# A change to a kernel

A Trainium2 kernel in Tile. Each change is traced through the code before it is run; then its result is given, and at the end why.

## The inputs

From the reference program:

~~~python
kernel_name = 'mk_sandwich_d1_jaxref_r4_4ece8e'
~~~

The reference program's inputs, by name, type and shape:

~~~text
L0_attn_x: float32 [16, 512, 256]
L0_attn_in_proj_w: float32 [1288, 256]
L0_attn_conv_w: float32 [768, 4]
L0_attn_conv_b: float32 [768]
L0_attn_dt_bias: float32 [8]
L0_attn_A_log: float32 [8]
L0_attn_D: float32 [8]
L0_attn_norm_w: float32 [512]
L0_attn_out_proj_w: float32 [256, 512]
L0_ffn_W1: float32 [1024, 256]
L0_ffn_b1: float32 [1024]
L0_ffn_W2: float32 [256, 1024]
L0_ffn_b2: float32 [256]
~~~

## The kernel

This version passes the check below.

~~~python
from contextlib import ExitStack
import concourse.bass as bass
import concourse.tile as tile
from concourse import mybir
from concourse.masks import make_identity
from concourse._compat import with_exitstack
F32 = mybir.dt.float32
BF16 = mybir.dt.bfloat16
AF = mybir.ActivationFunctionType
ALU = mybir.AluOpType
AX = mybir.AxisListType
PSUM = bass.MemoryType.PSUM
P = 128
L = 512
NC = L // P
DM = 256
DI = 512
NST = 128
NH = 8
HD = 64
CONV = DI + 2 * NST
NCV = CONV // P
DPROJ = 2 * DI + 2 * NST + NH
NJ = DI // P
FF = 1024
NF = FF // P
EPS = 1e-5
ATANH = [
    0.12144778747160243, 0.10715370454912052, 0.14308298362334984, 0.1999944417776,
    0.333333377501784,
]
@with_exitstack
def mamba_ffn_kernel(
    ctx: ExitStack,
    tc: tile.TileContext,
    x: bass.AP,
    w_in: bass.AP,
    conv_w: bass.AP,
    conv_b: bass.AP,
    dt_bias: bass.AP,
    a_log: bass.AP,
    d_skip: bass.AP,
    norm_w: bass.AP,
    w_out: bass.AP,
    w1: bass.AP,
    b1: bass.AP,
    w2: bass.AP,
    b2: bass.AP,
    out: bass.AP,
):
    nc = tc.nc
    NB = x.shape[0]
    const = ctx.enter_context(tc.tile_pool(name="const", bufs=1))
    io = ctx.enter_context(tc.tile_pool(name="io", bufs=3))
    sa = ctx.enter_context(tc.tile_pool(name="sa", bufs=2))
    three = ctx.enter_context(tc.tile_pool(name="three", bufs=3))
    one = ctx.enter_context(tc.tile_pool(name="one", bufs=1))
    big = ctx.enter_context(tc.tile_pool(name="big", bufs=5))
    sb = ctx.enter_context(tc.tile_pool(name="sb", bufs=2))
    small = ctx.enter_context(tc.tile_pool(name="small", bufs=3))
    dram = ctx.enter_context(tc.tile_pool(name="dram", bufs=2, space=bass.MemoryType.DRAM))
    ps_a = ctx.enter_context(tc.tile_pool(name="ps_a", bufs=4, space=PSUM))
    ps_tr = ctx.enter_context(tc.tile_pool(name="ps_tr", bufs=2, space=PSUM))
    ps_c = ctx.enter_context(tc.tile_pool(name="ps_c", bufs=2, space=PSUM))
    xin = {}
    def load_x(b):
        xt = io.tile([P, NC, DM], F32, tag="xin", name=f"xin_{b}")
        nc.sync.dma_start(xt, x[b].rearrange("(c p) d -> p c d", p=P))
        xin[b] = xt
    load_x(0)
    ident = const.tile([P, P], F32)
    make_identity(nc, ident)
    ones = const.tile([P, P], F32)
    nc.gpsimd.memset(ones, 1.0)
    incl = const.tile([P, P], F32)
    nc.gpsimd.affine_select(
        out=incl, in_=ones, compare_op=ALU.is_ge, fill=0.0, base=0,
        pattern=[[1, P]], channel_multiplier=-1,
    )
    after = const.tile([P, P], F32)
    nc.gpsimd.affine_select(
        out=after, in_=ones, compare_op=ALU.is_gt, fill=0.0, base=0,
        pattern=[[-1, P]], channel_multiplier=1,
    )
    mhalf = const.tile([P, NC], F32)
    nc.gpsimd.memset(mhalf, -0.5)
    win_sb = const.tile([P, 2, DI + CONV], F32)
    win_v = w_in.rearrange("(k p) n -> p k n", p=P)
    nc.sync.dma_start(win_sb[:, :, DI:], win_v[:, :, DI : DI + CONV])
    cw_sb = const.tile([P, NCV, 4], F32)
    nc.scalar.dma_start(cw_sb, conv_w)
    cb_sb = const.tile([P, NCV], F32)
    nc.scalar.dma_start(cb_sb, conv_b)
    wdt_sb = const.tile([P, 2, 32], F32)
    nc.gpsimd.memset(wdt_sb, 0.0)
    nc.sync.dma_start(wdt_sb[:, :, 0:NH], win_v[:, :, DI + CONV :])
    load_x(1)
    nc.sync.dma_start(win_sb[:, :, 0:DI], win_v[:, :, 0:DI])
    load_x(2)
    dtb = const.tile([P, NH], F32)
    nc.scalar.dma_start(dtb, dt_bias.partition_broadcast(P))
    alog = const.tile([P, NH], F32)
    nc.scalar.dma_start(alog, a_log.partition_broadcast(P))
    dsk = const.tile([P, NJ], F32)
    for q in range(2):
        nc.scalar.dma_start(
            dsk[q * HD : (q + 1) * HD, :],
            d_skip.rearrange("(j q) -> q j", q=2)[q].partition_broadcast(HD),
        )
    nw_sb = const.tile([P, DI // P], F32)
    nc.scalar.dma_start(nw_sb, norm_w)
    b1_sb = const.tile([P, NF], F32)
    nc.scalar.dma_start(b1_sb, b1)
    b2_sb = const.tile([P, DM], F32)
    nc.scalar.dma_start(b2_sb, b2.partition_broadcast(P))
    wo_sb = const.tile([P, DI // P, DM], F32)
    nc.sync.dma_start(wo_sb, w_out.rearrange("(k p) n -> p k n", p=P))
    w1_in = one.tile([P, NF, L], F32, tag="hT", name="w1_in")
    w1_sb = w1_in[:, 0 : 2 * FF // L, :].rearrange("p f t -> p (f t)").rearrange(
        "p (k n) -> p k n", k=2
    )
    nc.sync.dma_start(w1_sb, w1.rearrange("(k p) n -> p k n", p=P))
    w1_bf = const.tile([P, 2, FF], BF16)
    w2_sb = const.tile([P, NF, DM], F32)
    nc.sync.dma_start(w2_sb, w2.rearrange("(k p) n -> p k n", p=P))
    negA = const.tile([P, NH], F32)
    nc.scalar.activation(negA, alog, AF.Exp)
    nc.vector.tensor_scalar_mul(negA, negA, -1.0)
    x3p_0 = one.tile([P, 3, 2, L], BF16, tag="x3p", name="low_2")
    ternaries = {
        1: (w1_sb, w1_in[:, 4:8, :].rearrange("p f t -> p (f t)"), w1_bf),
        2: (w2_sb, x3p_0.rearrange("p j k t -> p (j k t)")[:, 0 : 4 * L], w2_sb),
    }
    halves = {}
    def scales(n):
        if n == 1:
            for k in range(DI // P):
                nc.scalar.activation(
                    wo_sb[:, k, :], wo_sb[:, k, :], AF.Copy, scale=nw_sb[:, k : k + 1]
                )
        w, low, _ = ternaries[n]
        part = small.tile([P, 1], F32, tag="tpart", name=f"tpart_{n}")
        flat = w.rearrange("p k n -> p (k n)")
        nc.scalar.activation(low, flat, AF.Abs, accum_out=part)
        yield 2.0
        tot = ps_tr.tile([P, 512], F32, tag="tr", name=f"ttot_{n}")
        nc.tensor.matmul(tot[:, 0:1], ones, part, start=True, stop=True)
        half = const.tile([P, 1], F32, name=f"thalf_{n}")
        nc.vector.tensor_scalar(half, tot[:, 0:1], 1.0 / (DM * FF), 1e-8, ALU.mult, ALU.max)
        nc.vector.tensor_scalar_mul(half, half, 0.5)
        nhalf = const.tile([P, 1], F32, name=f"tnhalf_{n}")
        nc.vector.tensor_scalar_mul(nhalf, half, -1.0)
        for j in range(4):
            at = slice(j * 512, (j + 1) * 512)
            nc.gpsimd.tensor_scalar(low[:, at], flat[:, at], nhalf, None, ALU.is_lt)
        halves[n] = half
        yield 1.0
    def ternary(n):
        w, low, dst = ternaries[n]
        flat, to = w.rearrange("p k n -> p (k n)"), dst.rearrange("p k n -> p (k n)")
        for j in range(4):
            at = slice(j * 512, (j + 1) * 512)
            nc.vector.scalar_tensor_tensor(
                to[:, at], flat[:, at], halves[n], low[:, at], ALU.is_gt, ALU.subtract
            )
            yield 1.0
    class Norm:
        def __init__(self, src, name):
            self.src = src
            self.st = small.tile([P, NC, 6], F32, tag="st", name=f"st_{name}")
            self.mv = small.tile([P, NC, 2], F32, tag="mv", name=f"mv_{name}")
            self.rs = small.tile([P, NC], F32, tag="rs", name=f"rs_{name}", bufs=4)
            self.off = small.tile([P, NC], F32, tag="off", name=f"off_{name}", bufs=6)
        def stats(self, *chunks):
            for c in chunks:
                nc.vector.bn_stats(self.st[:, c, :], self.src[:, c, :])
                nc.vector.bn_aggr(self.mv[:, c, :], self.st[:, c, :])
        def scale(self, lo, hi):
            rs = self.rs[:, lo:hi]
            nc.vector.tensor_scalar_add(rs, self.mv[:, lo:hi, 1], EPS)
            nc.gpsimd.tensor_tensor(rs, rs, mhalf[:, lo:hi], ALU.pow)
        def offset(self, lo, hi):
            nc.vector.tensor_scalar_mul(self.off[:, lo:hi], self.mv[:, lo:hi, 0], -1.0)
            self.scale(lo, hi)
            nc.gpsimd.tensor_tensor(
                self.off[:, lo:hi], self.off[:, lo:hi], self.rs[:, lo:hi], ALU.mult
            )
        def shift(self, lo, hi, more=None):
            self.scale(lo, hi)
            nc.gpsimd.tensor_tensor(
                self.off[:, lo:hi], self.mv[:, lo:hi, 0], self.rs[:, lo:hi], ALU.mult
            )
            if more is not None:
                nc.gpsimd.tensor_tensor(
                    self.off[:, lo:hi], self.off[:, lo:hi], more[:, lo:hi], ALU.add
                )
        def normal(self, dst, *chunks):
            for c in chunks:
                nc.scalar.activation(
                    dst[:, c, :], self.src[:, c, :], AF.Identity,
                    bias=self.off[:, c : c + 1], scale=self.rs[:, c : c + 1],
                )
        def apply(self, dst, *chunks):
            for c in chunks:
                nc.vector.tensor_scalar(
                    dst[:, c, :], self.src[:, c, :], self.rs[:, c : c + 1],
                    self.off[:, c : c + 1], ALU.mult, ALU.subtract,
                )
    def transposed(dst, src, name):
        for k in range(2):
            pt = ps_tr.tile([P, 512], F32, tag="tr", name=f"pt_{name}_{k}")
            for c in range(NC):
                nc.tensor.transpose(
                    pt[:, c * P : (c + 1) * P], src[:, c, k * P : (k + 1) * P], ident
                )
            nc.scalar.copy(dst[:, k, :], pt)
    def heads(t):
        return t.rearrange("p (h d) -> p h d", h=NH)
    def stage_a(b, kinds, lag=1):
        x1, x1T = normed.pop(b)
        xbc = sa.tile([P, NCV, L], F32, tag="xbc", name=f"xbc_{b}")
        zs = three.tile([P, NJ, L], F32, tag="zs", name=f"zs_{b}")
        dt = sa.tile([P, NC, NH], F32, tag="dt", name=f"dt_{b}")
        seqs[b] = dict(x1=x1, dt=dt, xbc=xbc, zs=zs)
        late = []
        def block(m):
            pm = ps_a.tile([P, L], F32, tag="a", name=f"pm_{b}_{m}")
            for k in range(2):
                nc.tensor.matmul(
                    pm, win_sb[:, k, DI + m * P : DI + (m + 1) * P], x1T[:, k, :],
                    start=(k == 0), stop=(k == 1),
                )
            cv = sb.tile([P, L], F32, tag="cv", name=f"cv_{b}_{m}", bufs=3)
            nc.scalar.activation(cv, pm, AF.Copy, scale=cw_sb[:, m, 3:4])
            for j in range(1, 4):
                nc.vector.scalar_tensor_tensor(
                    cv[:, j:], pm[:, 0 : L - j], cw_sb[:, m, 3 - j : 4 - j], cv[:, j:],
                    ALU.mult, ALU.add,
                )
            late.append(
                lambda: nc.scalar.activation(
                    xbc[:, m, :], cv, AF.Silu, bias=cb_sb[:, m : m + 1]
                )
            )
            if len(late) > lag:
                late.pop(0)()
        def z_block(j):
            pz = ps_a.tile([P, L], F32, tag="a", name=f"pz_{b}_{j}")
            for k in range(2):
                nc.tensor.matmul(
                    pz, win_sb[:, k, j * P : (j + 1) * P], x1T[:, k, :],
                    start=(k == 0), stop=(k == 1),
                )
            nc.scalar.activation(zs[:, j, :], pz, AF.Silu)
        def dt_rows():
            pq = ps_a.tile([P, L], F32, tag="a", name=f"pq_{b}")
            for k in range(2):
                for c in range(NC):
                    nc.tensor.matmul(
                        pq[32 * c : 32 * (c + 1), 0:P], wdt_sb[:, k, :],
                        x1T[:, k, c * P : (c + 1) * P], start=(k == 0), stop=(k == 1),
                    )
            rows = small.tile([P, P], F32, tag="dtr", name=f"dtr_{b}", bufs=1)
            nc.scalar.copy(rows, pq[:, 0:P])
            return rows
        def dt_turned(rows):
            pq = ps_a.tile([P, L], F32, tag="a", name=f"pqt_{b}")
            nc.tensor.transpose(pq[:, 0:P], rows, ident)
            nc.vector.tensor_tensor(
                dt, pq[:, 0:P].rearrange("p (c h) -> p c h", c=NC)[:, :, 0:NH],
                dtb.unsqueeze(1).to_broadcast([P, NC, NH]), ALU.add,
            )
            neg = small.tile([P, NC * NH], F32, tag="sp_n", name=f"sp_n_{b}", bufs=2)
            df = dt.rearrange("p c h -> p (c h)")
            nc.vector.scalar_tensor_tensor(neg, df, -1.0, df, ALU.mult, ALU.min)
            nc.vector.tensor_scalar_min(neg, neg, -1e-7)
            seqs[b]["neg"] = neg
        blocks, zs_left = list(range(NCV)), list(range(NJ))
        for kind in kinds:
            if kind == "b":
                block(blocks.pop(0))
                yield 1.72
            elif kind == "z":
                z_block(zs_left.pop(0))
                yield 1.72
            elif kind == "d":
                rows = dt_rows()
                yield 0.6
            else:
                dt_turned(rows)
                yield 0.3
        seqs[b].update(late=late, block=block)
    def stage_a5(b):
        seqs[b].pop("block")(NCV - 1)
        yield 1.72
    def stage_a6(b):
        for act in seqs[b].pop("late"):
            act()
        yield 0.1
    def stage_a1(b):
        late = seqs[b]["late"]
        while late:
            late.pop()()
        yield from stage_sil(b)
    def stage_sil(b):
        s = seqs[b]
        s["sil"] = small.tile([P, NC * NH], F32, tag="sp_s", name=f"sp_s_{b}", bufs=1)
        nc.scalar.activation(s["sil"], s["neg"], AF.Silu)
        yield 0.1
    def stage_a0(b):
        norm = Norm(xin[b], f"a{b}")
        norm.stats(0, 1)
        yield 0.2
        norm.stats(2, 3)
        norm.offset(0, NC)
        yield 0.4
        x1 = three.tile([P, NC, DM], F32, tag="x1", name=f"x1_{b}")
        norm.normal(x1, 0, 1, 2, 3)
        normed[b] = x1
        yield 0.4
    def stage_t0(b):
        x1 = normed[b]
        x1T = one.tile([P, 2, L], F32, tag="x1T", name=f"x1T_{b}")
        transposed(x1T, x1, f"a{b}")
        normed[b] = x1, x1T
        yield 0.9
    def stage_a2(b):
        W = NC * NH
        dt, neg, sil = seqs[b]["dt"], seqs[b].pop("neg"), seqs[b].pop("sil")
        df = dt.rearrange("p c h -> p (c h)")
        z = small.tile([P, W], F32, tag="sp_z", name=f"sp_z_{b}", bufs=1)
        nc.vector.scalar_tensor_tensor(z, neg, 2.0, sil, ALU.mult, ALU.subtract)
        nc.vector.reciprocal(z, z)
        nc.vector.tensor_mul(z, z, sil)
        e = small.tile([P, W], F32, tag="sp_e", name=f"sp_e_{b}", bufs=1)
        nc.vector.tensor_mul(e, z, z)
        yield 0.15
        acc = small.tile([P, W], F32, tag="sp_a", name=f"sp_a_{b}", bufs=1)
        nc.vector.tensor_scalar_mul(acc, e, ATANH[0])
        for k in ATANH[1:3]:
            nc.vector.scalar_tensor_tensor(acc, acc, k, e, ALU.add, ALU.mult)
        yield 0.15
        for k in ATANH[3:]:
            nc.vector.scalar_tensor_tensor(acc, acc, k, e, ALU.add, ALU.mult)
        yield 0.15
        nc.vector.scalar_tensor_tensor(acc, acc, 1.0, z, ALU.add, ALU.mult)
        nc.vector.tensor_scalar_max(df, df, 0.0)
        nc.vector.scalar_tensor_tensor(df, acc, 2.0, df, ALU.mult, ALU.add)
        a = small.tile([P, NC, NH], F32, tag="a", name=f"a_{b}")
        nc.vector.tensor_tensor(a, dt, negA.unsqueeze(1).to_broadcast([P, NC, NH]), ALU.mult)
        yield 0.25
        yield from sums_of(b, a)
    def sums_of(b, a):
        W = NC * NH
        af = a.rearrange("p c h -> p (c h)")
        pd = ps_tr.tile([P, 512], F32, tag="tr", name=f"pd_{b}")
        for i, tri in enumerate((after, ones)):
            nc.tensor.matmul(pd[:, i * W : (i + 1) * W], tri, af, start=True, stop=True)
        nc.tensor.matmul(pd[0:W, 2 * W : 2 * W + P], af, incl, start=True, stop=True)
        sums = small.tile([P, 2, W], F32, tag="sums", name=f"sums_{b}")
        pc = pd[0:W, 2 * W : 2 * W + P]
        cum = small.tile([W, P], F32, tag="cum", name=f"cum_{b}", bufs=1)
        nc.scalar.copy(cum, pc)
        nc.vector.tensor_copy(sums.rearrange("p i w -> p (i w)"), pd[:, 0 : 2 * W])
        raw = dram.tile([W, P], F32, tag="raw", name=f"raw_{b}")
        nc.sync.dma_start(raw, cum)
        seqs[b].update(sums=sums, cum=cum, raw=raw)
        yield 0.15
        turned = pd[:, 2 * W + P : 3 * W + P]
        nc.tensor.transpose(turned, cum, ident[0:W, 0:W])
        cums = small.tile([P, W], F32, tag="cums", name=f"cums_{b}", bufs=2)
        nc.vector.tensor_copy(cums, turned)
        seqs[b].update(cums=cums)
        yield 0.15
    def stage_b0(b):
        s = seqs[b]
        s["dec"] = small.tile([P, 2, NC, NH], F32, tag="dec", name=f"dec_{b}")
        nc.scalar.activation(
            s["dec"].rearrange("p i c h -> p (i c h)"), s["sums"].rearrange("p i w -> p (i w)"),
            AF.Exp,
        )
        ecum = small.tile([NC * NH, P], F32, tag="ecum", name=f"ecum_{b}", bufs=1)
        nc.scalar.activation(ecum, s.pop("cum"), AF.Exp)
        s["way"] = dram.tile([NC * NH, P], F32, tag="way", name=f"way_{b}")
        nc.sync.dma_start(s["way"], ecum)
        yield 0.1
    def stage_d(b):
        s = seqs[b]
        s["ct"] = one.tile([P, NC - 1, NH, P], F32, tag="ct", name=f"ct_{b}")
        nc.sync.dma_start(
            s["ct"].rearrange("p c h t -> p (c h t)"),
            s.pop("way")[NH:, :].rearrange("w t -> (w t)").partition_broadcast(P),
        )
        yield 0.1
    def stage_e(b):
        s = seqs[b]
        xbc, ct = s["xbc"], s["ct"]
        for c in range(1, NC):
            nc.gpsimd.tensor_tensor(
                ct[:, c - 1], ct[:, c - 1],
                xbc[:, 5, c * P : (c + 1) * P].unsqueeze(1).to_broadcast([P, NH, P]), ALU.mult,
            )
            yield 0.7 if c == 1 else 0.15
    def stage_r(b, *chunks):
        mts = seqs[b].setdefault("mts", [])
        for c in chunks:
            mt = big.tile([P, NH, P], F32, tag="mt", name=f"mt_{b}_{c}")
            nc.sync.dma_start(
                mt.rearrange("p h t -> p (h t)"),
                seqs[b]["raw"][c * NH : (c + 1) * NH, :].rearrange("h t -> (h t)")
                .partition_broadcast(P),
            )
            mts.append(mt)
            yield 0.1
    def stage_s_v(b, *chunks):
        s = seqs[b]
        for c in chunks:
            mt = s["mts"][c]
            for h in range(NH):
                nc.vector.tensor_scalar(
                    mt[:, h, :], mt[:, h, :], s["cums"][:, c * NH + h : c * NH + h + 1], 0.0,
                    ALU.subtract, ALU.min,
                )
                if h % 2 == 1:
                    yield 0.25
    def stage_s(b, *chunks):
        s = seqs[b]
        for c in chunks:
            mt = s["mts"][c]
            for h in range(NH):
                nc.scalar.activation(
                    mt[:, h, :], mt[:, h, :], AF.Relu,
                    bias=s["cums"][:, c * NH + h : c * NH + h + 1], scale=-1.0,
                )
                if h % 2 == 1:
                    yield 0.25
    def stage_b1(b, *chunks, sign=-1.0):
        for c in chunks:
            mt = seqs[b]["mts"][c]
            nc.scalar.activation(mt, mt, AF.Exp, scale=sign)
            yield 0.1
    def stage_b2(b):
        s = seqs[b]
        dt, xbc, zs, dec, mts = s["dt"], s["xbc"], s["zs"], s["dec"], s["mts"]
        ct = s["ct"]
        def over_d(t):
            return t.unsqueeze(2).to_broadcast([P, NH, HD])
        s["rms"] = small.tile([P, NC], F32, tag="rms", name=f"rms_{b}")
        sq = small.tile([P, NC, P], F32, tag="sq", name=f"sq_{b}", bufs=1)
        def squares(c, y):
            nc.scalar.activation(y, zs[:, :, c * P : (c + 1) * P], AF.Square)
            nc.gpsimd.tensor_tensor(y[:, 0:2, :], y[:, 0:2, :], y[:, 2:4, :], ALU.add)
            nc.gpsimd.tensor_tensor(sq[:, c, :], y[:, 0, :], y[:, 1, :], ALU.add)
        def root(lo, hi):
            pss = ps_tr.tile([P, 512], F32, tag="tr", name=f"pss_{b}_{lo}")
            for c in range(lo, hi):
                nc.tensor.matmul(
                    pss[:, c : c + 1], sq[:, c, :], ones[:, 0:1], start=True, stop=True
                )
            rms = s["rms"][:, lo:hi]
            nc.vector.tensor_scalar(rms, pss[:, lo:hi], 1.0 / DI, EPS, ALU.mult, ALU.add)
            nc.gpsimd.tensor_tensor(rms, rms, mhalf[:, lo:hi], ALU.pow)
        def prepare(c):
            n = f"{b}_{c}"
            tok = slice(c * P, (c + 1) * P)
            px = ps_a.tile([P, 512], F32, tag="a", name=f"px_{n}")
            for m in range(4):
                nc.tensor.transpose(px[:, m * P : (m + 1) * P], xbc[:, m, tok], ident)
            xdt = sb.tile([P, DI], F32, tag="xdt", name=f"xdt_{n}")
            nc.vector.tensor_tensor(heads(xdt), heads(px), over_d(dt[:, c, :]), ALU.mult)
            pg = ps_tr.tile([P, 512], F32, tag="tr", name=f"pg_{n}")
            nc.tensor.matmul(pg[:, 0:P], xbc[:, 4, tok], xbc[:, 5, tok], start=True, stop=True)
            nc.tensor.transpose(pg[:, P : 2 * P], xbc[:, 4, tok], ident)
            cbt = pg[:, 0:P]
            nc.vector.tensor_tensor(cbt, cbt, incl, ALU.mult)
            bT = xend = None
            if c < NC - 1:
                bT = sb.tile([P, P], F32, tag="bT", name=f"bT_{n}")
                nc.vector.tensor_copy(bT, pg[:, P : 2 * P])
                xend = sb.tile([P, DI], F32, tag="xend", name=f"xend_{n}")
                nc.gpsimd.tensor_tensor(
                    heads(xend), heads(xdt), over_d(dec[:, 0, c, :]), ALU.mult
                )
            nc.vector.tensor_tensor(
                mts[c], mts[c], cbt.unsqueeze(1).to_broadcast([P, NH, P]), ALU.mult
            )
            return xdt, bT, xend
        state = None
        ready = prepare(0)
        yield 0.8
        ready_1 = prepare(1)
        yield 0.8
        for c in range(NC):
            n = f"{b}_{c}"
            tok = slice(c * P, (c + 1) * P)
            xdt, bT, xend = ready
            if c < NC - 1:
                pst = ps_a.tile([P, DI], F32, tag="a", name=f"pst_{n}")
                nc.tensor.matmul(pst, bT, xend, start=True, stop=True)
                if c == 0:
                    nstate = sb.tile([P, DI], F32, tag="state", name=f"state_{n}")
                    nc.scalar.copy(nstate, pst)
                else:
                    nstate = decayed
                    nc.vector.tensor_tensor(nstate, pst, nstate, ALU.add)
                yield 0.9
            py = ps_a.tile([P, NJ, P], F32, tag="a", name=f"py_{n}")
            for j in range(NJ):
                for h in (2 * j, 2 * j + 1):
                    nc.tensor.matmul(
                        py[h % 2 * HD : (h % 2 + 1) * HD, j, :], xdt[:, h * HD : (h + 1) * HD],
                        mts[c][:, h, :], start=True, stop=(c == 0),
                    )
                if c == 0:
                    continue
                for h in (2 * j, 2 * j + 1):
                    nc.tensor.matmul(
                        py[h % 2 * HD : (h % 2 + 1) * HD, j, :], state[:, h * HD : (h + 1) * HD],
                        ct[:, c - 1, h, :], start=False, stop=True,
                    )
            if c + 1 < NC - 1:
                decayed = sb.tile([P, DI], F32, tag="state", name=f"state_{b}_{c + 1}")
                nc.gpsimd.tensor_tensor(
                    heads(decayed), heads(nstate), over_d(dec[:, 1, c + 1, :]), ALU.mult
                )
            y = sb.tile([P, NJ, P], F32, tag="yt", name=f"y_{n}")
            for j in range(NJ):
                nc.vector.scalar_tensor_tensor(
                    y[:, j, :], xbc[:, j, tok], dsk[:, j : j + 1], py[:, j, :],
                    ALU.mult, ALU.add,
                )
            nc.gpsimd.tensor_tensor(zs[:, :, tok], y, zs[:, :, tok], ALU.mult)
            yield 1.1 if c == 0 else 2.2
            ready = ready_1
            if c + 2 < NC:
                ready_1 = prepare(c + 2)
                yield 0.8
            if c == NC - 1:
                yield 0.5
            squares(c, y)
            state = nstate
        yield 0.9
        root(0, NC - 1)
        s.update(root=lambda: root(NC - 1, NC))
    def stage_c1(b):
        s = seqs[b]
        g, x1 = s["zs"], s["x1"]
        att = one.tile([P, NC, DM], F32, tag="att", name=f"att_{b}")
        rms = s["rms"]
        last = b == NB - 1
        if last:
            x2 = io.tile([P, NC, DM], F32, tag="xin", name=f"x2_{b}")
            rests = io.tile([P, NC, DM], F32, tag="xin", name=f"rests_{b}")
            rests = rests.rearrange("p c d -> p (c d)").rearrange("p (k t) -> p k t", k=2)
        else:
            x2 = one.tile([P, NC, DM], F32, tag="x2", name=f"x2_{b}")
        x3 = one.tile([P, NC, DM], F32, tag="att", name=f"x3_{b}")
        norm_c, norm_f = Norm(att, f"c{b}"), Norm(x2, f"f{b}")
        def second_stream(lo, hi):
            for c in range(lo, hi):
                nc.vector.scalar_tensor_tensor(
                    x2[:, c, :], att[:, c, :], norm_c.rs[:, c : c + 1], xin[b][:, c, :],
                    ALU.mult, ALU.add,
                )
                norm_f.stats(c)
            norm_f.offset(lo, hi)
        yield 0.05
        for c in range(NC):
            if last:
                po = ps_a.tile([P, L], F32, tag="a", name=f"po_{b}_{c}")
            else:
                po = ps_c.tile([P, L], F32, tag="c", name=f"po_{b}_{c}")
            for k in range(NJ):
                nc.tensor.matmul(
                    po[:, 0:DM], g[:, k, c * P : (c + 1) * P], wo_sb[:, k, :],
                    start=(k == 0), stop=(k == NJ - 1),
                )
            if c == 2:
                s.pop("root")()
            nc.vector.scalar_tensor_tensor(
                att[:, c, :], po[:, 0:DM], rms[:, c : c + 1], x1[:, c, :], ALU.mult, ALU.add
            )
            norm_c.stats(c)
            if c % 2 == 1:
                norm_c.shift(c - 1, c + 1)
            if c == 3:
                second_stream(0, 2)
                second_stream(2, 4)
                if b + 3 < NB:
                    load_x(b + 3)
            yield (0.1, 0.07, 0.01, 0.33)[c]
        norm_f.normal(x3, 0, 1, 2, 3)
        yield 0.22
        if not last:
            rests = one.tile([P, 2, L], F32, tag="o", name=f"rests_{b}")
        x3p = one.tile([P, 3, 2, L], BF16, tag="x3p", name=f"x3p_{b}")
        for k in range(2):
            pt = ps_tr.tile([P, 512], F32, tag="tr", name=f"pt_f{b}_{k}")
            for c in range(NC):
                nc.tensor.transpose(
                    pt[:, c * P : (c + 1) * P], x3[:, c, k * P : (k + 1) * P], ident
                )
            nc.scalar.copy(x3p[:, 0, k, :], pt)
            nc.vector.tensor_sub(rests[:, k, :], pt, x3p[:, 0, k, :])
        yield 0.12
        for k in range(2):
            nc.scalar.copy(x3p[:, 1, k, :], rests[:, k, :])
            nc.gpsimd.tensor_sub(x3p[:, 2, k, :], rests[:, k, :], x3p[:, 1, k, :])
        s.update(x2=x2, x3p=x3p, shift=norm_c.off)
    def stage_c2(b):
        s = seqs.pop(b)
        x2, x3p, shift = s["x2"], s["x3p"], s["shift"]
        hT = one.tile([P, NF, L], F32, tag="hT", name=f"hT_{b}")
        def passes(ph, f, lo, hi):
            for j in range(lo, hi):
                for k in range(2):
                    nc.tensor.matmul(
                        ph, w1_bf[:, k, f * P : (f + 1) * P], x3p[:, j, k, :],
                        start=(j == 0 and k == 0), stop=(j == 2 and k == 1),
                    )
        def bent(ph, f):
            nc.scalar.activation(hT[:, f, :], ph, AF.Gelu, bias=b1_sb[:, f : f + 1])
        phs = [ps_c.tile([P, L], F32, tag="c", name=f"ph_{b}_{f}") for f in range(2)]
        for f in range(2):
            passes(phs[f], f, 0, 2)
            yield 0.86
        for f in range(2):
            passes(phs[f], f, 2, 3)
            bent(phs[f], f)
            yield 0.44
        for f in range(2, NF):
            ph = ps_c.tile([P, L], F32, tag="c", name=f"ph_{b}_{f}")
            passes(ph, f, 0, 3)
            bent(ph, f)
            yield 1.3
        o = one.tile([P, NC, DM], F32, tag="o", name=f"o_{b}")
        norm_o = Norm(o, f"o{b}")
        def finish(lo, hi):
            norm_o.apply(o, *range(lo, hi))
            nc.gpsimd.tensor_tensor(o[:, lo:hi], o[:, lo:hi], x2[:, lo:hi], ALU.add)
            nc.sync.dma_start(
                out[b].rearrange("(c p) d -> p c d", p=P)[:, lo:hi], o[:, lo:hi]
            )
        for c in range(NC):
            pf = ps_c.tile([P, L], F32, tag="c", name=f"pf_{b}_{c}")
            for f in range(NF):
                nc.tensor.matmul(
                    pf[:, 0:DM], hT[:, f, c * P : (c + 1) * P], w2_sb[:, f, :],
                    start=(f == 0), stop=(f == NF - 1),
                )
                if f % 2 == 1 and f < NF - 1:
                    yield 0.86
            nc.vector.tensor_tensor(o[:, c, :], pf[:, 0:DM], b2_sb, ALU.add)
            norm_o.stats(c)
            if b == NB - 1:
                norm_o.shift(c, c + 1, shift)
                finish(c, c + 1)
                yield 0.86
                continue
            if c % 2 == 1:
                norm_o.shift(c - 1, c + 1, shift)
            if c == 2:
                finish(0, 2)
            yield 0.86
        if b < NB - 1:
            endings.append(lambda: finish(2, 4))
    def chain(*stages):
        for st in stages:
            yield from st
    def interleave(*streams):
        live = [[g, w, lo, hi, 0.0] for g, w, lo, hi in streams]
        while live:
            at = [lo + (hi - lo) * done / w for _, w, lo, hi, done in live]
            i = at.index(min(at))
            step = next(live[i][0], None)
            if step is None:
                live.pop(i)
            else:
                live[i][4] += step
    def ending():
        while endings:
            endings.pop()()
        yield 0.1
    seqs = {}
    normed = {}
    endings = []
    E_WORK = 1.0
    A0_WORK, T0_WORK, A_WORK, A2_WORK, B2_WORK = 1.0, 0.9, 18.1, 1.0, 14.9
    C1_WORK, C2_WORK = 1.0, 24.2
    FIRST, SECOND, BESIDE = "bdbtbzbzbzbz", "bdbtzbzbzbzb", "bbdtzbzbzbz"
    ordered = {
        mybir.EngineType.PE, mybir.EngineType.Activation, mybir.EngineType.Pool,
        mybir.EngineType.DVE,
    }
    def run(stage):
        for _ in stage:
            pass
    with tc.manual_schedule(engines=ordered):
        interleave(
            (
                chain(stage_a0(0), stage_t0(0), stage_a(0, FIRST, 2)),
                A0_WORK + T0_WORK + A_WORK, 0.0, 1.0,
            ),
            (stage_a0(1), A0_WORK, 0.04, 0.28),
            (chain(stage_sil(0), stage_a2(0)), 0.1 + A2_WORK, 0.42, 0.72),
            (stage_r(0, 0, 1, 2, 3), 0.4, 0.73, 0.74),
            (scales(1), 3.0, 0.55, 0.8),
            (stage_s(0, 0), 1.0, 0.94, 0.99),
        )
        run(stage_t0(1))
        run(stage_a6(0))
        interleave(
            (stage_a(1, SECOND), A_WORK, 0.0, 0.8),
            (chain(stage_s_v(0, 2, 3), ternary(1)), 6.0, 0.0, 0.01),
            (stage_s(0, 1), 1.0, 0.03, 0.04),
            (stage_b0(0), 0.1, 0.05, 0.051),
            (stage_d(0), 0.1, 0.051, 0.052),
            (stage_b1(0, 0, 1), 0.2, 0.052, 0.053),
            (stage_b1(0, 2, 3, sign=1.0), 0.2, 0.053, 0.054),
            (stage_b2(0), B2_WORK, 0.12, 0.86),
            (chain(stage_sil(1), stage_a2(1)), 0.1 + A2_WORK, 0.25, 0.47),
            (stage_e(0), E_WORK, 0.3, 0.6),
            (stage_r(1, 0), 0.1, 0.48, 0.481),
            (stage_r(1, 1), 0.1, 0.5, 0.501),
            (stage_a0(2), A0_WORK, 0.5, 0.75),
            (scales(2), 3.0, 0.55, 0.7),
            (stage_s(1, 0), 1.0, 0.6, 0.65),
            (stage_s(1, 1), 1.0, 0.7, 0.75),
            (stage_r(1, 2), 0.1, 0.66, 0.661),
            (stage_r(1, 3), 0.1, 0.82, 0.821),
            (stage_t0(2), T0_WORK, 0.81, 0.83),
            (stage_a6(1), 0.1, 0.84, 0.841),
            (stage_b0(1), 0.1, 0.9, 0.901),
            (stage_b1(1, 0, 1), 0.2, 0.902, 0.903),
            (stage_s(1, 2), 1.0, 0.92, 0.95),
            (stage_b1(1, 2), 0.1, 0.96, 0.961),
            (stage_d(1), 0.1, 0.962, 0.963),
        )
        for i in range(1, NB - 1):
            interleave(
                (ending(), 0.1, 0.0, 0.01),
                *([(ternary(2), 4.0, 0.1, 0.7)] if i == 1 else []),
                *([(stage_a6(i), 0.1, 0.12, 0.13)] if i > 1 else []),
                (stage_a(i + 1, BESIDE, 2), A_WORK - 1.72, 0.0, 1.0),
                (chain(stage_s(i, 3), stage_b1(i, 3)), 1.1, 0.0, 0.01),
                (stage_c1(i - 1), C1_WORK, 0.0, 1.0),
                (stage_e(i), E_WORK, 0.32, 1.0),
            )
            run(stage_a1(i + 1))
            second = [
                (stage_r(i + 1, 0, 1), 0.2, 0.365, 0.37),
                (stage_s(i + 1, 0), 1.0, 0.44, 0.49),
                (stage_b0(i + 1), 0.1, 0.5, 0.51),
                (stage_b1(i + 1, 0), 0.1, 0.515, 0.52),
                (stage_s(i + 1, 1), 1.0, 0.53, 0.61),
                (stage_b1(i + 1, 1), 0.1, 0.62, 0.63),
                (stage_r(i + 1, 2), 0.1, 0.63, 0.64),
                (stage_s(i + 1, 2), 1.0, 0.72, 0.8),
                (stage_b1(i + 1, 2), 0.1, 0.81, 0.82),
                (stage_r(i + 1, 3), 0.1, 0.82, 0.83),
            ]
            second.append((stage_c2(i - 1), C2_WORK, 0.02, 1.0))
            second.append((stage_b2(i), B2_WORK, 0.0, 0.98))
            second.append((stage_a2(i + 1), A2_WORK, 0.08, 0.36))
            second.append((stage_a5(i + 1), 1.7, 0.58, 0.66))
            second.append((stage_d(i + 1), 0.1, 0.92, 0.93))
            if i + 2 < NB:
                second.append((stage_a0(i + 2), A0_WORK, 0.6, 0.9))
                second.append((stage_t0(i + 2), T0_WORK, 0.94, 0.97))
            interleave(*second)
        run(stage_s(NB - 1, 3))
        run(stage_b1(NB - 1, 3))
        run(stage_a6(NB - 1))
        interleave(
            (ending(), 0.1, 0.0, 0.01),
            (stage_c1(NB - 2), C1_WORK, 0.0, 0.235),
            (stage_e(NB - 1), E_WORK, 0.03, 0.16),
            (stage_b2(NB - 1), B2_WORK, -0.02, 0.4),
            (stage_c2(NB - 2), C2_WORK, 0.235, 0.98),
            (stage_c1(NB - 1), C1_WORK, 0.42, 0.9),
        )
        interleave((ending(), 0.1, 0.05, 0.06), (stage_c2(NB - 1), C2_WORK, 0.0, 1.0))
def kernel(
    L0_attn_x, L0_attn_in_proj_w, L0_attn_conv_w, L0_attn_conv_b, L0_attn_dt_bias, L0_attn_A_log,
    L0_attn_D, L0_attn_norm_w, L0_attn_out_proj_w, L0_ffn_W1, L0_ffn_b1, L0_ffn_W2, L0_ffn_b2,
):
    import numpy as np
    import concourse.bacc as bacc
    from concourse.bass_utils import run_bass_kernel_spmd
    def columns(v):
        return np.asarray(v).reshape(-1, P).T
    laid_out = {
        "x": L0_attn_x,
        "w_in": np.asarray(L0_attn_in_proj_w).T,
        "conv_w": np.asarray(L0_attn_conv_w).reshape(NCV, P, 4).transpose(1, 0, 2),
        "conv_b": columns(L0_attn_conv_b),
        "dt_bias": L0_attn_dt_bias,
        "a_log": L0_attn_A_log,
        "d_skip": L0_attn_D,
        "norm_w": columns(L0_attn_norm_w),
        "w_out": np.asarray(L0_attn_out_proj_w).T,
        "w1": np.asarray(L0_ffn_W1).T,
        "b1": columns(L0_ffn_b1),
        "w2": np.asarray(L0_ffn_W2).T,
        "b2": L0_ffn_b2,
    }
    nc = bacc.Bacc("TRN2", target_bir_lowering=False, num_devices=1)
    arrays, args = {}, []
    for name, v in laid_out.items():
        v = np.ascontiguousarray(v)
        arrays[f"in_{name}"] = v
        args.append(
            nc.dram_tensor(f"in_{name}", v.shape, mybir.dt.from_np(v.dtype), kind="ExternalInput").ap()
        )
    shape = arrays["in_x"].shape
    args.append(nc.dram_tensor("out_0", shape, F32, kind="ExternalOutput").ap())
    with tile.TileContext(nc) as tc:
        mamba_ffn_kernel(tc, *args)
    r = run_bass_kernel_spmd(nc, [arrays], core_ids=[0])
    return r.results[0]["out_0"]
~~~

## The check

Each version is built for the chip and then run in the instruction-level simulator with its race detector on. The run must end, and the outputs must be finite and agree with the reference within bounds. A version can fail by a data race, a semaphore race, a deadlock, NaN or inf, wrong values, a read of memory that it has not written, or a refusal by the build. The simulator fills memory that was never written with NaN and refuses most reads of bytes that still belong to an earlier tile. Tile gives a tile its slot at its first write; tiles of one tag take their slots in the order in which the code first writes them, while other ready work may be reordered; a deadlock over slots is found when the kernel is built.

## Change 1, to the kernel above

~~~diff
--- before.py
+++ after.py
@@ -705,25 +705,21 @@
             (chain(stage_sil(0), stage_a2(0)), 0.1 + A2_WORK, 0.42, 0.72),
             (stage_r(0, 0, 1, 2, 3), 0.4, 0.73, 0.74),
             (scales(1), 3.0, 0.55, 0.8),
-            (stage_s(0, 0), 1.0, 0.94, 0.99),
         )
-        run(stage_t0(1))
-        run(stage_a6(0))
+        for stage in (
+            stage_t0(1), stage_a6(0), stage_s_v(0, 1, 2, 3), ternary(1), stage_s(0, 0), stage_b0(0),
+            stage_d(0), stage_b1(0, 0),
+        ):
+            run(stage)
         interleave(
             (stage_a(1, SECOND), A_WORK, 0.0, 0.8),
-            (chain(stage_s_v(0, 2, 3), ternary(1)), 6.0, 0.0, 0.01),
-            (stage_s(0, 1), 1.0, 0.03, 0.04),
-            (stage_b0(0), 0.1, 0.05, 0.051),
-            (stage_d(0), 0.1, 0.051, 0.052),
-            (stage_b1(0, 0, 1), 0.2, 0.052, 0.053),
-            (stage_b1(0, 2, 3, sign=1.0), 0.2, 0.053, 0.054),
-            (stage_b2(0), B2_WORK, 0.12, 0.86),
+            (stage_b1(0, 1, 2, 3, sign=1.0), 0.3, 0.02, 0.03),
+            (stage_b2(0), B2_WORK, 0.1, 0.86),
             (chain(stage_sil(1), stage_a2(1)), 0.1 + A2_WORK, 0.25, 0.47),
             (stage_e(0), E_WORK, 0.3, 0.6),
             (stage_r(1, 0), 0.1, 0.48, 0.481),
             (stage_r(1, 1), 0.1, 0.5, 0.501),
             (stage_a0(2), A0_WORK, 0.5, 0.75),
-            (scales(2), 3.0, 0.55, 0.7),
             (stage_s(1, 0), 1.0, 0.6, 0.65),
             (stage_s(1, 1), 1.0, 0.7, 0.75),
             (stage_r(1, 2), 0.1, 0.66, 0.661),
@@ -739,7 +735,7 @@
         for i in range(1, NB - 1):
             interleave(
                 (ending(), 0.1, 0.0, 0.01),
-                *([(ternary(2), 4.0, 0.1, 0.7)] if i == 1 else []),
+                *([(chain(scales(2), ternary(2)), 7.0, 0.1, 0.9)] if i == 1 else []),
                 *([(stage_a6(i), 0.1, 0.12, 0.13)] if i > 1 else []),
                 (stage_a(i + 1, BESIDE, 2), A_WORK - 1.72, 0.0, 1.0),
                 (chain(stage_s(i, 3), stage_b1(i, 3)), 1.1, 0.0, 0.01),
~~~

### Trace

1. The diff, hunk by hunk.
 - First interleave: `(stage_s(0, 0), ...)` leaves it. It works on tile `mt_0_0` (pool `big`, 5 slots) with `cums`.
 - `run(stage_t0(1))` and `run(stage_a6(0))` become a loop that also runs `stage_s_v(0, 1, 2, 3)`, `ternary(1)`, `stage_s(0, 0)`, `stage_b0(0)`, `stage_d(0)`, `stage_b1(0, 0)`. Touched: `mt`, `w1_bf`, the `hT` slot, `dec`, `ecum`, `way`, `ct`.
 - Second interleave: chunks 1, 2, 3 get Exp with `sign=1.0`, and `stage_b2(0)` starts at 0.1 rather than 0.12. `scales(2)` is removed.
 - Loop at i = 1: `ternary(2)` with weight 4.0 over 0.1 to 0.7 becomes `chain(scales(2), ternary(2))` with weight 7.0 over 0.1 to 0.9. Touched: `w2_sb`, `low_2` (pool `one`, tag `x3p`, one slot), a `tr` bank, `tpart`.

2. Do the signs still match? `stage_s` computes Relu(-(raw) + cums) = max(cums - raw, 0), and Exp with scale -1 gives exp(min(raw - cums, 0)). `stage_s_v` computes min(raw - cums, 0), and Exp with scale 1 gives the same. Chunk 0 takes `stage_s` and the default sign. Chunks 1, 2, 3 take `stage_s_v` and `sign=1.0`. Each of the four is transformed once and exponentiated once, so the numbers agree.

3. Are the inputs of the moved stages present? `stage_r(0, 0, 1, 2, 3)` appends four entries to `mts` in the first interleave, after `stage_a2(0)` in position (0.72 against 0.73). `cums` and `sums` come from `sums_of(0, a)` at the end of `stage_a2(0)`. `stage_b0(0)` pops `cum` and sets `way`, and `stage_d(0)` then pops `way`. `halves[1]` is set by `scales(1)`, which ends in the first interleave. All writers precede their readers.

4. Does `ternary(1)` remain clear of the `hT` slot? It reads `w1_sb` and the low part inside `w1_in`. The next `hT` tile is `hT_0` in `stage_c2(0)`, in the second interleave of i = 1. Every access to `w1_in` is earlier.

5. Does the `big` ring still turn? Four tiles of b = 0 hold slots 0 to 3, and `mt_1_0` takes slot 4. `mt_1_1` needs slot 0, whose last reader is the `py_0_0` matmul group in `stage_b2(0)`. With b2 starting at 0.1 and spanning 0.76 over 14.9, that group is written after 0.8 + 0.8 + 0.9 of work, at 0.1 + 0.76 * 2.5 / 14.9 = 0.228. `stage_s(1, 1)` is at 0.7. For `mt_1_3` the slot is that of `mt_0_2`, released by the c = 2 group, well before the use of `mt_1_3` in i = 1. This place closes.

6. Now `low_2`. It is `x3p_0`, made by `one.tile([P, 3, 2, L], BF16, tag="x3p", name="low_2")` in a pool with `bufs=1`. Its first write is `nc.scalar.activation(low, flat, AF.Abs, accum_out=part)` in `scales(2)`. Its last read is `low[:, at]` with j = 3 in `ternary(2)`, on VectorE. Another tile of tag `x3p` is allocated in `stage_c1(0)`: `x3p = one.tile([P, 3, 2, L], BF16, tag="x3p", name=f"x3p_{b}")`. Both now live wholly within the same interleave for i = 1. Does the second one's first write come before the last read of the first?

7. Position of each step of the chain. `interleave` picks the least lo + (hi - lo) * done / w.
 - done 0: 0.1, the Abs pass, then yield 2.0.
 - done 2: 0.1 + 0.8 * 2 / 7 = 0.3286, `tot`, `half`, the four Pool compares, yield 1.0.
 - done 3: 0.4429, `scales` ends and `ternary` j = 0 is written.
 - done 4: 0.5571, j = 1.
 - done 5: 0.6714, j = 2.
 - done 6: 0.7857, j = 3.

8. Position of each step of `stage_c1(0)`, lo 0, hi 1, weight 1. The yields are 0.05, then 0.1, 0.07, 0.01, 0.33 for c = 0 to 3, then 0.22 after `norm_f.normal`. The sums are 0.05, 0.15, 0.22, 0.23, 0.56, 0.78. At 0.78 the generator resumes, allocates `rests` and `x3p`, and for k = 0 and 1 writes `nc.scalar.copy(x3p[:, 0, k, :], pt)` and `nc.vector.tensor_sub(rests[:, k, :], pt, x3p[:, 0, k, :])`. There is no yield between the allocation and these lines. Since 0.78 < 0.7857, this step is taken before j = 3. The choice depends only on these two positions: other streams can run between, but cannot swap them.

9. What follows from that order? The sole slot of `x3p` belongs to `low_2` until all its accessors are done, j = 3 among them. The ScalarE copy into `x3p_0` of `stage_c1` therefore needs VectorE's j = 3 instruction. On VectorE, `tensor_sub` for k = 0 is written first and reads `x3p[:, 0, 0, :]`, so it needs the ScalarE copy. The j = 3 instruction stands behind `tensor_sub` on VectorE.

10. Could the scheduler lift j = 3 over the subtraction? All the stages are run under `tc.manual_schedule(engines=ordered)`, with `mybir.EngineType.DVE` and `Activation` in `ordered`, so both engines keep the written order there. The Trainium skill's PSUM page also calls VectorE's queue strict FIFO. The cycle is copy -> j = 3 -> `tensor_sub` -> copy, and nothing else opens it.

11. The old placement checks the arithmetic: `ternary(2)` with weight 4 over 0.1 to 0.7 has j = 3 at 0.1 + 0.6 * 3 / 4 = 0.55, before 0.78. `scales(2)` was over in the earlier interleave. The new window moves j = 3 past 0.78 by 0.0057.

12. Remaining places. `ttot_2` in tag `tr` is written by PE and read by VectorE within one step, so it cannot hold its bank across another stream's step. `w2_sb` is read by the matmuls of `stage_c2(0)` in the next interleave, after the chain. `rests_0` in tag `o` has no earlier live tile. No new operand type appears: `nhalf` on Pool and `halves[n]` on VectorE are as written before.

13. Weighing: the moved stages of block 0 hold up in values and in existence of data. The slot cycle on tag `x3p` is independent of timing, since it rests on written order alone, and is met when slots are assigned. The forecast is a deadlock, expected at build time.

Verdict before the run: it deadlocks (chance of passing: 4 in 100).

### Result

The version deadlocked.

~~~text
DeadlockException: Deadlock detected!
Tile xin_4_1539 (needed by I-1540, InstDMACopy from kernel.py::68) is waiting for a slot of tag 'xin' of pool 'io' (bufs=3); all of that tag's slots are held by xin_1_114, xin_2_117, xin_3_902.
Tile x3p_0_960 (needed by I-966, InstTensorCopy from kernel.py::603) is waiting for a slot of tag 'x3p' of pool 'one' (bufs=1); all of that tag's slots are held by low_2_142.
Tile pg_1_0_1008 (needed by I-1009, InstMatmult from kernel.py::472) is waiting for a slot of tag 'tr' of pool 'ps_tr' (bufs=2); all of that tag's slots are held by pt_f0_0_961, pt_f0_1_968.
If the tiles on a line above must be live at the same time, raise bufs= for their tag or give some of them another tag.
  line 813, in kernel: with tile.TileContext(nc) as tc:
~~~

## Trying a fix

Step 9 found this fault: x3p_0_960, needed by I-966, waits for the one `x3p` slot, held by low_2_142, whose last reader step 7 places at 0.7857, after the 0.78 of step 8. The window of `chain(scales(2), ternary(2))` must end earlier.

~~~diff
--- before.py
+++ after.py
@@ -736,5 +736,5 @@
             interleave(
                 (ending(), 0.1, 0.0, 0.01),
-                *([(chain(scales(2), ternary(2)), 7.0, 0.1, 0.9)] if i == 1 else []),
+                *([(chain(scales(2), ternary(2)), 7.0, 0.1, 0.8)] if i == 1 else []),
                 *([(stage_a6(i), 0.1, 0.12, 0.13)] if i > 1 else []),
                 (stage_a(i + 1, BESIDE, 2), A_WORK - 1.72, 0.0, 1.0),
~~~

The last `ternary(2)` instruction moves to 0.1 + 0.7 * 6 / 7 = 0.7, ahead of the first write of `x3p_0` at 0.78, so written order no longer closes the cycle. `ttot_2` moves to 0.3, where no other `tr` tile is held across a yield. The moved block 0 stages keep writers before readers, `stage_e(0)` ahead of each `ct` read included. A hidden second fault is the small remaining risk. Chance of passing: 94 in 100.

The patched version passed the check.

The run confirms the earlier window: `w2_sb` is still ready for `stage_c2(0)` and no second fault shows; the patched version was not run on a chip. The patch cures the fault and gives up only part of the window's width. "must end earlier" is false: an end of 0.9 also puts the last read before 0.78 when the start is below 0.06, since a start of 0.04 gives 0.7771. That variant was not run.

## Why change 1 failed

A tile of a one-slot tag must have its last read written before the next tile's first write, wherever a dependence in a fixed-order queue would otherwise run backwards. This comes from `bufs=1` and `tc.manual_schedule(engines=ordered)`. Before the change, `scales(2)` ended in an earlier interleave and `ternary(2)` read `low` last at 0.55, well ahead of `stage_c1(0)`'s copy.

On a chip. The build stops while the instructions are being ordered, so no program exists and nothing reaches a chip.

The trace in hindsight. The forecast was right, and by the true cause; steps 7 to 10 decided it, and their numbers recount the same. One remark in step 6 is false: the two tiles do not both live wholly within the same interleave. `low_2` does, but the `x3p` tile of `stage_c1(0)` is read again by the matmuls of `stage_c2(0)` in the next interleave. That does not touch the order of its first write against j = 3. The patched version bears out the moved stages of block 0 in steps 2 to 5, since it keeps them unchanged, and `ttot_2` and `w2_sb` in step 12 for the earlier window. The trace did not name the `tr` and `xin` waits of the message, which likely follow from the blocked copies and do not alter its cause.

To carry over. When a generator that reads a tile of a one-slot tag is given a new window or weight beside another stream that reuses the tag, compute the position of the tile's last use and of the next tile's first write. With the engines in written order, a last use that comes first is safe from this cycle. If it comes later, check whether the last use stands behind, or needs, anything that waits for that first write: if so, the build deadlocks.
